# A change to a kernel

A Trainium2 kernel in raw Bass. Each change is traced through the code before it is run; then its result is given, and at the end why.

## The inputs

From the reference program:

~~~python
kernel_name = 'mk_sandwich_d1_jaxref_r4_7a4c79'
_drawn_inputs = setup_inputs
def setup_inputs(seed: int=0):
    np.random.seed(seed)
    _w = jnp.asarray
    def _L0_attn_setup():
        import jax, jax.numpy as jnp
        import numpy as np
        B, N, D = (8, 256, 256)
        H = 16
        HD = D // H
        key = jax.random.key(seed)
        ks = jax.random.split(key, 5)
        s = 0.02
        return {'x': jax.random.normal(ks[0], (B, N, D), dtype=jnp.float32), 'w_attn': jax.random.normal(ks[1], (D, 3 * D), dtype=jnp.float32) * s, 'b_attn': jnp.zeros((3 * D,), dtype=jnp.float32), 'w_proj': jax.random.normal(ks[2], (D, D), dtype=jnp.float32) * s, 'b_proj': jnp.zeros((D,), dtype=jnp.float32)}
    _L0_attn_in = _L0_attn_setup()
    def _L0_ffn_setup():
        import jax, jax.numpy as jnp
        import numpy as np
        D_IN, D_HID = (256, 1024)
        def _ternary(key, shape):
            return jax.random.randint(key, shape, -1, 2).astype(jnp.float32)
        def _tlin(x, w, s):
            return jnp.einsum('bsi,oi->bso', x, w) * s
        key = jax.random.key(seed)
        ks = jax.random.split(key, 12)
        inv = lambda fan: 1.0 / np.sqrt(fan).astype(np.float32)
        return {'x': jax.random.normal(ks[0], (4, 512, D_IN), dtype=jnp.float32), 'w1_w': _ternary(ks[1], (D_HID, D_IN)), 'w1_s': jax.random.uniform(ks[2], (D_HID,), dtype=jnp.float32) * inv(D_IN), 'w2_w': _ternary(ks[3], (D_HID, D_IN)), 'w2_s': jax.random.uniform(ks[4], (D_HID,), dtype=jnp.float32) * inv(D_IN), 'h1_w': _ternary(ks[5], (D_HID, D_HID)), 'h1_s': jax.random.uniform(ks[6], (D_HID,), dtype=jnp.float32) * inv(D_HID), 'h2_w': _ternary(ks[7], (D_HID, D_HID)), 'h2_s': jax.random.uniform(ks[8], (D_HID,), dtype=jnp.float32) * inv(D_HID), 'w3_w': _ternary(ks[9], (D_IN, D_HID)), 'w3_s': jax.random.uniform(ks[10], (D_IN,), dtype=jnp.float32) * inv(D_HID)}
    _L0_ffn_in = _L0_ffn_setup()
    _d = {'L0_attn_x': _L0_attn_in['x'], 'L0_attn_w_attn': _L0_attn_in['w_attn'], 'L0_attn_b_attn': _L0_attn_in['b_attn'], 'L0_attn_w_proj': _L0_attn_in['w_proj'], 'L0_attn_b_proj': _L0_attn_in['b_proj'], 'L0_ffn_w1_w': _L0_ffn_in['w1_w'], 'L0_ffn_w1_s': _L0_ffn_in['w1_s'], 'L0_ffn_w2_w': _L0_ffn_in['w2_w'], 'L0_ffn_w2_s': _L0_ffn_in['w2_s'], 'L0_ffn_h1_w': _L0_ffn_in['h1_w'], 'L0_ffn_h1_s': _L0_ffn_in['h1_s'], 'L0_ffn_h2_w': _L0_ffn_in['h2_w'], 'L0_ffn_h2_s': _L0_ffn_in['h2_s'], 'L0_ffn_w3_w': _L0_ffn_in['w3_w'], 'L0_ffn_w3_s': _L0_ffn_in['w3_s']}
    _x0 = _d['L0_attn_x']
    _d['L0_attn_x'] = jax.random.normal(jax.random.fold_in(jax.random.key(seed), 1), (1, 4096, 256), dtype=_x0.dtype)
    del _x0
    return _d
def setup_inputs(seed=0):
    import zlib
    import numpy as np
    out = dict(_drawn_inputs(seed))
    spreads = {'L0_attn_b_attn': (0.0, 0.1), 'L0_attn_b_proj': (0.0, 0.1)}
    factors = {}
    for name, (base, spread) in spreads.items():
        noise = np.random.default_rng([zlib.crc32(name.encode()), seed]).standard_normal(out[name].shape)
        drawn = base * np.exp(spread * noise) if base else spread * noise
        out[name] = jnp.asarray(drawn.astype(out[name].dtype))
    for name, factor in factors.items():
        out[name] = (out[name] * factor).astype(out[name].dtype)
    return out
~~~

## The kernel

This version passes the check below. Parts that the changes do not touch are left out, as marked.

~~~python
from contextlib import ExitStack
import concourse.bass as bass
from concourse import mybir
F32 = mybir.dt.float32
BF = mybir.dt.bfloat16
FR = mybir.dt.float32r
I32 = mybir.dt.int32
ALU = mybir.AluOpType
ACT = mybir.ActivationFunctionType
AX = mybir.AxisListType
T = 4096
D = 256
H = 16
HD = 16
F = 1024
CW = 512
NC = T // CW
GH = 4
NG = H // GH
SLOTS = 4
PBN = 8
STB = [0, 1, 2]
MXB = [3, 4, 5]
OUB = [6, 7]
MARGIN = 3
NEG = -1.0e30
EPS = 1e-5
KPART = [0, 0, 1, 0, 2, 1]
QPART = [0, 1, 0, 2, 0, 1]
ROWS = 96
# ... lines 31 to 34 left out
class Program:
# ... lines 36 to 38 left out
    def put(self, engine, make, wait=(), inc=None, general=False):
        wait = [w for w in wait if w is not None]
        step = None
        if inc is not None:
            step = 16 if engine == "sync" or isinstance(make, Dma) else 1
            inc.n += step
        self.queues[engine].append((make, wait, inc, step, general))
        return (inc, inc.n) if inc is not None else None
    def branch(self, flag, ready):
# ... lines 48 to 50 left out
        queue = self.queues[engine]
# ... lines 52 to 63 left out
    def emit(self, e, queue, reached):
        for make, wait, inc, step, _ in queue:
            for sem, value in wait:
                if reached.get(id(sem), 0) < value:
# ... lines 68 to 70 left out
            if inc is not None:
                ins.then_inc(inc.handle, step)
class Dma:
    def __init__(self, dst, src):
        self.dst, self.src = (a.bitcast(F32) if a.dtype == FR else a for a in (dst, src))
    def __call__(self, e):
        return e.dma_start(self.dst, self.src)
def build(nc, x, w_attn, b_attn, b_qk, w_proj, b_proj, w1t, w1_s, w2t, w2_s, h1t, h1_s, h2t, h2_s,
          w3t, w3_s, ident, out):
    scr = nc.dram_tensor("qk_parts", (3, 2 * D, T), BF, kind="Internal").ap()
    mscr = nc.dram_tensor("row_max", (NG * NC, 3, GH * CW), BF, kind="Internal").ap()
    oscr = nc.dram_tensor("attn_out", (D, T), F32, kind="Internal").ap()
    dscr = nc.dram_tensor("attn_den", (H, T), F32, kind="Internal").ap()
    ctx = ExitStack()
    with ctx:
        def sb(name, shape, dt=F32):
            return ctx.enter_context(nc.sbuf_tensor(name, shape, dt))
        def sem(name):
            return Count(ctx.enter_context(nc.semaphore(name)))
        base = -(-nc.sbuf_base // 32) * 32
        sb("area", [128, 18432 + 16384 + 8192 + 8704])
        def at(name, first, n, dt=F32):
            return nc.alloc_sbuf_tensor_at(name, [128, n], dt, offset=base + 4 * first)
        A0, A1, A2, A3 = 0, 18432, 18432 + 16384, 18432 + 16384 + 8192
        r4 = at("r4", A0, 18432)
        r1 = at("r1", A1, 16384)
        r2 = at("r2", A2, 8192)
        V = at("V", A3, 8704)[:, :].rearrange("p (t h d) -> p t h d", t=T // 128, h=H)
        wres = at("wres", A0, 14336, FR)
        tail = at("tail", A0 + 14336, 3072)
# ... lines 101 to 110 left out
        flag = sb("flag", [1, 1])
        idf = sb("idf", [128, 128])
        idb = sb("idb", [128, 128], BF)
        mask_q = sb("mask_q", [128, 128], BF)
        mask_k = sb("mask_k", [128, 128], BF)
        wa = r2[:, 4096:5632].rearrange("p (k n) -> p k n", k=2)
        ba = sb("ba", [128, 4])
        bv = sb("bv", [128, D])
        stats = sb("stats", [128, 4, 6])
        mv = sb("mv", [128, 4, 2])
        ve = sb("ve", [128, 4])
        rstd = sb("rstd", [128, 4])
        half = sb("half", [128, 4])
# ... lines 124 to 127 left out
        ps = ctx.enter_context(nc.psum_tensor("ps", [128, 8, 512], F32))
        KS = r1[:, :].bitcast(BF).rearrange("p (b h t) -> p b h t", b=2, h=GH)
        QS = r2[:, 0:4096].bitcast(BF).rearrange("p (s h t) -> p s h t", s=SLOTS, h=GH)
        PB = r2[:, 4096:8192].rearrange("p (n t) -> p n t", n=PBN)
        P = Program()
        put = P.put
# ... lines 134 to 136 left out
        t_id = put("sync", Dma(idf[:, :], ident), inc=s_id)
# ... lines 138 to 140 left out
        t_w = put("sync", Dma(bv[:, :], b_attn[2 * D:3 * D].rearrange("(a n) -> a n", a=1)
                              .to_broadcast([128, D])), inc=s_w)
# ... lines 143 to 148 left out
        t_c = put("vector", lambda e: e.tensor_copy(idb[:, :], idf[:, :]), [t_id], s_c)
# ... lines 150 to 158 left out
        s_st = sem("s_st")
        s_pw = sem("s_pw")
        def norm_scale(tiles, ready):
            for i, a in enumerate(tiles):
                t = put("vector", lambda e, i=i, a=a: e.bn_stats(stats[:, i, :], a), ready, s_st)
            for i in range(4):
                t1 = put("vector", lambda e, i=i: e.bn_aggr(mv[:, i, :], stats[:, i, :]), [t], s_st)
            t2 = put("vector", lambda e: e.tensor_scalar(ve[:, :], mv[:, :, 0:2].rearrange(
                "p i c -> p c i")[:, 1, :], EPS, None, ALU.add), [t1], s_st)
            return put("gpsimd", lambda e: e.tensor_tensor(rstd[:, :], ve[:, :], half[:, :],
                       ALU.pow), [t2], s_pw)
        def cut(buf):
            o = buf * 9216
            v = r4[:, o:o + 9216]
            return dict(
                X=v[:, 0:1024].rearrange("p (i d) -> p i d", i=4),
                XT=v[:, 1024:2048].rearrange("p (k t) -> p k t", k=2),
                T0=v[:, 2048:4096].rearrange("p (f t) -> p f t", f=4),
                R=v[:, 4096:6144].rearrange("p (f t) -> p f t", f=4),
                TP=[v[:, 6144 + 1024 * i:7168 + 1024 * i].bitcast(BF)
                    .rearrange("p (f t) -> p f t", f=4) for i in range(3)])
        bufs = [cut(0), cut(1)]
        s_x = [sem("s_x0"), sem("s_x1")]
        s_xn = sem("s_xn")
        s_tr = sem("s_tr")
        s_xt = sem("s_xt")
        s_qk = sem("s_qk")
        s_t0 = sem("s_t0")
        s_pt = sem("s_pt")
        s_v = sem("s_v")
        s_ve = sem("s_ve")
        s_scr = sem("s_scr")
        s_ksl = [sem(f"s_k{g}") for g in range(NG)]
        s_ql = [sem(f"s_q{s}") for s in range(SLOTS)]
        xn_done, parts_done, scr_done, xt_done, t_pv = {}, {}, {}, {}, {}
        bank_free = [t_c] * 8
        scr_sems = [sem("s_scr0"), sem("s_scr1")]
        xload = {}
        def load_x(c):
            b = bufs[c % 2]
            xload[c] = put("sync", Dma(b["X"], x[c * CW:(c + 1) * CW, :].rearrange(
                "(i p) d -> p i d", p=128)), [xn_free.get(c - 2)], s_x[c % 2])
        xn_free = {}
        def load_k(g, c, wait):
            last = None
            for i in range(6):
                last = put("sync", Dma(
                    KS[16 * i:16 * i + 16, g % 2, :, c * CW:(c + 1) * CW],
                    scr[KPART[i], D + 64 * g:D + 64 * g + 64, c * CW:(c + 1) * CW].rearrange(
                        "(h d) t -> d h t", d=HD)), wait, s_ksl[g])
            return last
        kload = {}
        load_x(0)
        load_x(1)
        for c in range(NC):
            b = bufs[c % 2]
            t_r = norm_scale([b["X"][:, i, :] for i in range(4)], [xload[c]])
            for i in range(4):
                t_xn = put("vector", lambda e, b=b, i=i: e.tensor_scalar(
                    b["X"][:, i, :], b["X"][:, i, :], mv[:, i, 0:1], rstd[:, i:i + 1],
                    ALU.subtract, ALU.mult), [t_r], s_xn)
            for k in range(2):
                for i in range(4):
                    t_tr = put("tensor", lambda e, b=b, k=k, i=i: e.transpose(
                        ps[:, k, 128 * i:128 * i + 128], b["X"][:, i, 128 * k:128 * k + 128],
                        idf[:, :]), [t_xn, bank_free[k], t_id], s_tr)
            xn_free[c] = t_tr
            for k in range(2):
                t_xt = put("scalar", lambda e, b=b, k=k: e.copy(b["XT"][:, k, :], ps[:, k, :]),
                           [t_tr, t_pv.get(c - 2)], s_xt)
                bank_free[k] = t_xt
            if c + 2 < NC:
                load_x(c + 2)
            for f in range(4):
                for k in range(2):
                    t_qk = put("tensor", lambda e, b=b, f=f, k=k: e.matmul(
                        ps[:, 2 + f % 2, :], wa[:, k, 128 * f:128 * f + 128], b["XT"][:, k, :],
                        start=(k == 0), stop=(k == 1)), [t_xt, t_w, bank_free[2 + f % 2]],
                        s_qk if k else None)
                t_t0 = put("scalar", lambda e, b=b, f=f: e.activation(
                    b["T0"][:, f, :], ps[:, 2 + f % 2, :], ACT.Identity, bias=ba[:, f:f + 1]),
                    [t_qk, parts_done.get(c - 2)], s_t0)
                bank_free[2 + f % 2] = t_t0
                put("vector", lambda e, b=b, f=f: e.tensor_copy(
                    b["TP"][0][:, f, :], b["T0"][:, f, :]), [t_t0, scr_done.get(c - 2)], s_pt)
            for i in range(4):
                for k in range(2):
                    t_v = put("tensor", lambda e, b=b, i=i, k=k: e.matmul(
                        ps[:, 4 + i % 2, 0:D], b["XT"][:, k, 128 * i:128 * i + 128],
                        wa[:, k, 2 * D:3 * D], start=(k == 0), stop=(k == 1)),
                        [bank_free[4 + i % 2]], s_v if k else None)
                bank_free[4 + i % 2] = put("vector", lambda e, c=c, i=i: e.tensor_tensor(
                    V[:, 4 * c + i, :, 0:HD], ps[:, 4 + i % 2, 0:D].rearrange(
                        "p (h d) -> p h d", h=H), bv[:, :].rearrange("p (h d) -> p h d", h=H),
                    ALU.add), [t_v, t_w], s_ve)
            t_pv[c] = t_v
            t_a = (s_pt, s_pt.n)
            for f in range(4):
                t_b = put("vector", lambda e, b=b, f=f: e.tensor_tensor(
                    b["R"][:, f, :], b["T0"][:, f, :], b["TP"][0][:, f, :], ALU.subtract),
                    [t_a], s_pt)
            for f in range(4):
                t_d = put("vector", lambda e, b=b, f=f: e.tensor_copy(
                    b["TP"][1][:, f, :], b["R"][:, f, :]), [t_b], s_pt)
            for f in range(4):
                parts_done[c] = put("vector", lambda e, b=b, f=f: e.tensor_tensor(
                    b["TP"][2][:, f, :], b["R"][:, f, :], b["TP"][1][:, f, :], ALU.subtract),
                    [t_d], s_pt)
            for i in range(3):
                scr_done[c] = put("sync", Dma(
                    scr[i].rearrange("(f p) t -> p f t", p=128)[:, :, c * CW:(c + 1) * CW],
                    b["TP"][i]), [t_a, parts_done[c]], scr_sems[c % 2])
            kload[0, c] = (0, [scr_done[c]])
        for g in range(2):
            for c in range(NC):
                t_k = load_k(g, c, [scr_done[c]])
            kload[g] = t_k
        units = []
        for g in range(NG):
            order = range(NC) if g % 2 == 0 else range(NC - 1, -1, -1)
            units += [(g, c) for c in order]
        s_ap = sem("s_ap")
        s_mx = sem("s_mx")
        s_mt = sem("s_mt")
# ... lines 283 to 287 left out
        s_pv = sem("s_pv")
        s_oc = sem("s_oc")
        s_os = [sem("s_os0"), sem("s_os1")]
        OB = tail[:, 1024:2048].rearrange("p (b t) -> p b t", b=2)
        qload, mload, st_done, os_done = {}, {}, {}, {}
        ms_done, mw_done = {}, {}
        ap_free = [bank_free[b] for b in MXB]
        st_free = [bank_free[b] for b in STB]
        pb_free = [None] * PBN
        o_free = [t_c, t_c]
        npiece = 0
        scr_all = [scr_done[NC - 2], scr_done[NC - 1]]
        def load_q(u):
            g, c = units[u]
            s = u % SLOTS
            for i in range(6):
                qload[u] = put("sync", Dma(
                    QS[16 * i:16 * i + 16, s, :, :],
                    scr[QPART[i], 64 * g:64 * g + 64, c * CW:(c + 1) * CW].rearrange(
                        "(h d) t -> d h t", d=HD)), [*scr_all, st_done.get(u - SLOTS)], s_ql[s])
        def piece(u, h, qt, k):
            nonlocal npiece
            g, c = units[u]
            b = npiece % len(MXB)
            npiece += 1
            n = CW if k < c else 128 * (qt + 1)
            bank = ps[:, MXB[b], :]
            lhs = QS[0:ROWS, u % SLOTS, h, 128 * qt:128 * qt + 128]
            rhs = KS[0:ROWS, g % 2, h, CW * k:CW * k + n]
            diag = k == c
            t = put("tensor", lambda e: e.matmul(bank[:, 0:n], lhs, rhs, start=True,
                    stop=not diag), [ap_free[b], qload[u], kload[g], *scr_all],
                    None if diag else s_ap)
            if diag:
                t = put("tensor", lambda e: e.matmul(bank[:, n - 128:n], idb[:, :], mask_q[:, :],
                        start=False, stop=True), [t_mask, t_c], s_ap)
            dst = mp[:, u % 2, 4 * h + qt, k:k + 1]
            ap_free[b] = put("vector", lambda e: e.tensor_reduce(dst, bank[:, 0:n], AX.X, ALU.max),
                             [t], s_mx)
        def row_max(u):
            nonlocal npiece
            g, c = units[u]
            b = npiece % len(MXB)
            npiece += 1
            bank = ps[:, MXB[b], :]
            t = put("vector", lambda e: e.tensor_reduce(mm[:, :], mp[:, u % 2, :, 0:c + 1], AX.X,
                    ALU.max), [(s_mx, s_mx.n), (s_mt, s_mt.n)], s_ms)
            t = put("tensor", lambda e: e.transpose(bank[0:16, 0:128], mm[:, :], idf[:, :]),
                    [t, ap_free[b]], s_mt)
            t = put("vector", lambda e: e.tensor_scalar(m1[:, 0, :], bank[0:16, 0:128], -1.0, None,
                    ALU.mult), [t, mw_done.get(u - 1)], s_ms)
            t = put("vector", lambda e: e.scalar_tensor_tensor(
                out=mr[:, :], in0=bank[0:16, 0:128], scalar=-1.0, in1=m1[:, 0, :], op0=ALU.mult,
                op1=ALU.subtract), [t], s_ms)
            ap_free[b] = t
            t = put("vector", lambda e: e.tensor_copy(m1[:, 1, :], mr[:, :]), [t], s_ms)
            t = put("vector", lambda e: e.tensor_tensor(m1[:, 2, :], mr[:, :], m1[:, 1, :],
                    ALU.subtract), [t], s_ms)
            mw_done[u] = put("sync", Dma(mscr[u].rearrange("i (p q) -> p i q", q=128), m1[:, :, :]),
                             [t], s_mw[u % 2])
            s = u % SLOTS
            mload[u] = put("sync", Dma(QS[ROWS:ROWS + 3, s, :, :].rearrange("i h t -> i (h t)"),
                           mscr[u]), [mw_done[u], st_done.get(u - SLOTS)], s_mr[s])
        nst = 0
        def scores(u, kt, h):
            nonlocal nst
            g, c = units[u]
            off = 128 * max(0, kt - 4 * c)
            b = nst % len(STB)
            pb = nst % PBN
            nst += 1
            bank = ps[:, STB[b], :]
            diag = kt >= 4 * c
            lhs = KS[0:ROWS + 3, g % 2, h, 128 * kt:128 * kt + 128]
            rhs = QS[0:ROWS + 3, u % SLOTS, h, off:CW]
            t = put("tensor", lambda e: e.matmul(bank[:, off:CW], lhs, rhs, start=True,
                    stop=not diag), [st_free[b], mload[u], qload[u], kload[g]],
                    None if diag else s_sT)
            if diag:
                t = put("tensor", lambda e: e.matmul(bank[:, off:off + 128], idb[:, :],
                        mask_k[:, :], start=False, stop=True), [t_mask], s_sT)
            st_done[u] = t
            st_free[b] = put("scalar", lambda e: e.activation(PB[:, pb, off:CW], bank[:, off:CW],
                             ACT.Exp, scale=HD ** -0.5), [t, pb_free[pb]], s_ex)
            return st_free[b], pb
        def values(u, kt, done):
            g, c = units[u]
            off = 128 * max(0, kt - 4 * c)
            o = ps[:, OUB[u % 2], :]
            for h in range(GH):
                ex, pb = done[h]
                t = put("tensor", lambda e, h=h, pb=pb: e.matmul(
                    o[32 * h:32 * h + HD + 1, off:CW], V[:, kt, GH * g + h, :],
                    PB[:, pb, off:CW], start=(kt == 0), stop=(kt == 4 * c + 3),
                    tile_position=(0, 32 * h)), [done[-1][0], o_free[u % 2]],
                    s_pv if h == 3 else None)
            for ex, pb in done:
                pb_free[pb] = t
            return t
        def flush(u, t):
            g, c = units[u]
            ob = OB[:, u % 2, :]
            t = put("scalar", lambda e: e.copy(ob, ps[:, OUB[u % 2], :]),
                    [t, *os_done.get(u - 2, [])], s_oc)
            o_free[u % 2] = t
            for h in range(GH):
                put("sync", Dma(oscr[16 * (GH * g + h):16 * (GH * g + h) + 16,
                                     c * CW:(c + 1) * CW], ob[32 * h:32 * h + 16, :]),
                    [t], s_os[u % 2])
                z = put("sync", Dma(dscr[GH * g + h:GH * g + h + 1, c * CW:(c + 1) * CW],
                                    ob[32 * h + 16:32 * h + 17, :]), [t], s_os[u % 2])
            os_done[u] = [z]
        def row_max_pieces():
            for u, (g, c) in enumerate(units):
                for h in range(GH):
                    for qt in range(4):
                        for k in range(c + 1):
                            piece(u, h, qt, k)
                            if (h, qt, k) == (GH - 1, 3, c):
                                row_max(u)
                            yield
# ... lines 409 to 413 left out
        WP = tail[:, 0:512].rearrange("p (k n) -> p k n", k=2)
        S1 = tail[:, 512:520]
        S2 = tail[:, 520:528]
        G1 = tail[:, 528:536]
        G2 = tail[:, 536:544]
        STG = [tail[:, 2048 + 512 * i:2560 + 512 * i] for i in range(2)]
        LO = wst[:, 0:512]
        HI = wst[:, 512:1024]
        h2hi = nc.dram_tensor("h2_hi", (F, F), F32, kind="Internal").ap()
        lows = {n: nc.dram_tensor(f"low_{n}", shape, F32, kind="Internal").ap()
# ... lines 424 to 429 left out
        s_wd = sem("s_wd")
        s_we = sem("s_we")
        s_wl = sem("s_wl")
        free4 = [*scr_all, parts_done[NC - 1], (s_tr, s_tr.n), t_pv[NC - 1]]
        def split_weights():
            n = 0
            abs_done, lo_out, hi_out = {}, None, None
            put("sync", Dma(WP, w_proj.rearrange("(k p) n -> p k n", p=128)), free4, s_wl)
            for dst, src in ((S1, w1_s), (S2, w2_s), (G1, h1_s), (G2, h2_s)):
                put("sync", Dma(dst, src), free4, s_wl)
            for name, src, res in (("w1", w1t, W1), ("w2", w2t, W2), ("h1", h1t, H1),
                                   ("h2", h2t, None), ("w3", w3t, W3)):
                K, N = src.shape
                kk, nn = max(1, 512 // N), min(512, N)
                for k in range(0, K // 128, kk):
                    for j in range(0, N, nn):
                        def part(a):
                            return a.rearrange("(k p) n -> p k n", p=128)[:, k:k + kk, j:j + nn]
                        def flat(a):
                            return a.rearrange("p (k n) -> p k n", k=kk)
                        stage = STG[n % 2]
                        hi = flat(HI) if res is None else res[:, k:k + kk, j:j + nn]
                        t = put("sync", Dma(flat(stage), part(src)),
                                [*free4, abs_done.get(n - 2)], s_wx[n % 2])
                        yield
                        th = put("scalar", lambda e, hi=hi, st=stage: e.copy(hi, flat(st)),
                                 [t, *free4, hi_out if res is None else None], s_wh)
                        yield
                        tl = put("gpsimd", lambda e, hi=hi, st=stage: e.tensor_tensor(
                            flat(LO), flat(st), hi, ALU.subtract), [th, lo_out, (s_wa, s_wa.n)], s_wb)
                        lo_out = put("sync", Dma(part(lows[name]), flat(LO)), [tl], s_wd)
                        if res is None:
                            hi_out = put("sync", Dma(part(h2hi), flat(HI)), [th], s_we)
                        yield
                        abs_done[n] = put("scalar", lambda e, n=n, st=stage: e.activation(
                            st, LO, ACT.Abs, accum_out=acc[:, n:n + 1]), [tl], s_wa)
                        n += 1
                        yield
            self_done.extend([abs_done[n - 1], lo_out, hi_out])
# ... lines 469 to 471 left out
        begin = [sum(length[:u]) for u in range(len(units))]
        def wanted(t):
            return sum(4 * n * min(max((t - (b - n - MARGIN)) / n, 0), 1)
                       for b, n in zip(begin, length))
        for u in range(min(SLOTS, len(units))):
            load_q(u)
        pieces = row_max_pieces()
        queued = step = 0
        late = None
        for u in range(len(units)):
            if u and u + SLOTS - 1 < len(units):
                load_q(u + SLOTS - 1)
            if u % NC == 0 and 2 <= u // NC + 1 < NG:
                for c in range(NC):
                    kload[u // NC + 1] = load_k(u // NC + 1, c, [st_done[u - 1], *scr_all])
            for kt in range(length[u]):
                while queued < wanted(step):
                    next(pieces, None)
                    queued += 1
                goal = wanted(step + 1)
                done = []
                for h in range(GH):
                    done.append(scores(u, kt, h))
                    while queued < goal - (3 - h) * (goal - wanted(step)) / 4:
                        next(pieces, None)
                        queued += 1
                if late is not None:
                    t_last = values(*late)
                    if late[1] == length[late[0]] - 1:
                        flush(late[0], t_last)
                late = (u, kt, done)
                step += 1
                if step > 24 and step % 2:
                    next(split, None)
        for _ in split:
            pass
# ... lines 508 to 510 left out
        attn = [*os_done[u_last - 1], *os_done[u_last]]
        pe_end = t_last
        XX = [late3[:, 1024 * b:1024 + 1024 * b].rearrange("p (i d) -> p i d", i=4)
              for b in range(2)]
        YY = late3[:, 2048:3072].rearrange("p (i d) -> p i d", i=4)
        OT = late3[:, 3072:4096].rearrange("p (k t) -> p k t", k=2)
        ZZ = late3[:, 3072:4096].rearrange("p (i d) -> p i d", i=4)
        BP = late3[:, 4096:4352]
        S3 = late3[:, 4352:4608]
        DN = tail[:, 1024:2048].rearrange("p (k t) -> p k t", k=2)
        SG = [tail[:, 2048 + 512 * b:2560 + 512 * b] for b in range(2)]
        XT = [[xtr[:, 2048 * b + 1024 * i:2048 * b + 1024 * i + 1024].rearrange(
            "p (k t) -> p k t", k=2) for i in range(2)] for b in range(2)]
        HA = [har[:, 4096 * i:4096 * i + 4096].rearrange("p (k t) -> p k t", k=8) for i in range(2)]
        HB = [hbr[:, 4096 * i:4096 * i + 4096].rearrange("p (k t) -> p k t", k=8) for i in range(2)]
        WL = wlr[:, :]
        for dst, src in ((BP, b_proj), (S3, w3_s)):
# ... lines 528 to 551 left out
        s_in = [sem("s_in0"), sem("s_in1")]
# ... lines 553 to 565 left out
        s_out = [sem("s_o0"), sem("s_o1")]
        last_exp = (s_ex, s_ex.n)
        fin = (s_oc, s_oc.n)
        bank = {b: [last_exp, fin, *ap_free, pe_end] for b in range(8)}
        on_done, pj_done, y_free, t3_done, l1_done, out_done = {}, {}, {}, {}, {}, {}
        ot_free = [pe_end]
        in_done = {}
        def load_in(c):
            for k in range(2):
# ... lines 575 to 577 left out
                for h in range(8):
                    put("sync", Dma(DN[16 * h:16 * h + 16, k, :],
                                    dscr[8 * k + h:8 * k + h + 1, c * CW:(c + 1) * CW]
                                    .to_broadcast([16, CW])), [on_done.get(c - 1)], s_in[c % 2])
            in_done[c] = put("sync", Dma(XX[c % 2], x[c * CW:(c + 1) * CW, :].rearrange(
                "(i p) d -> p i d", p=128)), [out_done.get(c - 2)], s_in[c % 2])
        def front_a(c):
            X, Y = XX[c % 2], YY
            t = put("vector", lambda e: e.reciprocal(DN, DN), [in_done[c]], s_on)
            on_done[c] = t = put("vector", lambda e: e.tensor_tensor(OT, OT, DN, ALU.mult), [t], s_on)
            for i in range(4):
                b = 4 + i % 2
                for k in range(2):
                    tp = put("tensor", lambda e, b=b, i=i, k=k: e.matmul(
                        ps[:, b, 0:D], OT[:, k, 128 * i:128 * i + 128], WP[:, k, :],
                        start=(k == 0), stop=(k == 1)), [t, t_wl, *bank[b]], s_pj if k else None)
                ty = put("vector", lambda e, b=b, i=i: e.tensor_tensor(
                    Y[:, i, :], ps[:, b, 0:D], BP, ALU.add), [tp, t3_done.get(c - 1)], s_y)
                bank[b] = [ty]
            pj_done[c] = tp
            tr = norm_scale([Y[:, i, :] for i in range(4)], [ty])
            for i in range(4):
                t = put("vector", lambda e, i=i: e.tensor_scalar(
                    Y[:, i, :], Y[:, i, :], mv[:, i, 0:1], rstd[:, i:i + 1], ALU.subtract,
                    ALU.mult), [tr], s_y)
            t = put("vector", lambda e: e.tensor_tensor(X, X, Y, ALU.add), [t], s_x1)
            tr = norm_scale([X[:, i, :] for i in range(4)], [t])
            for i in range(4):
                t = put("vector", lambda e, i=i: e.tensor_scalar(
                    Y[:, i, :], X[:, i, :], mv[:, i, 0:1], rstd[:, i:i + 1], ALU.subtract,
                    ALU.mult), [tr], s_y)
            y_free[c] = t
# ... lines 610 to 628 left out
        def product(name, W, m, src, nk, wait):
# ... lines 630 to 634 left out
            for k in range(nk):
                put("tensor", lambda e, k=k: e.matmul(ps[:, b, :], W[:, k, ms], src[0][:, k, :],
                    start=(k == 0), stop=False), [*wait(k), *bank[b]])
                tw = put("tensor", lambda e, k=k: e.matmul(ps[:, b, :], low[:, k, :],
                         src[0][:, k, :], start=False, stop=False), [tl],
# ... lines 640 to 643 left out
            return b, t
        def two_parts(a, dst, m, wait):
            th = put("vector", lambda e: e.tensor_copy(dst[0][:, m, :], a), wait, s_sp)
            return put("vector", lambda e: e.tensor_tensor(dst[1][:, m, :], a, dst[0][:, m, :],
                       ALU.subtract), [th], s_sp)
        nsg = 0
        def layer1(c):
# ... lines 651 to 667 left out
            return done
        def layer(name, W, S, src, dst, ready, free, s):
            nonlocal nsg
            done = []
# ... lines 672 to 681 left out
        def layer4(c, ready):
            X = XX[c % 2]
# ... lines 684 to 748 left out
def kernel(**inputs):
# ... lines 750 to 771 left out
    args = [nc.dram_tensor(k, v.shape, mb.dt.from_np(v.dtype), kind="ExternalInput").ap()
            for k, v in arrays.items()]
    out = nc.dram_tensor("out_0", (T, D), F32, kind="ExternalOutput").ap()
# ... lines 775 to 778 left out
~~~

## The check

Each version is built for the chip and then run in the instruction-level simulator with its race detector on. The run must end, and the outputs must be finite and agree with the reference within bounds. A version can fail by a data race, a semaphore race, a deadlock, NaN or inf, wrong values, a read of memory that it has not written, or a refusal by the build. The simulator fills memory that was never written with NaN and refuses most reads of bytes that still belong to an earlier tile. The race detector takes semaphore waits and drains, with what follows from them, as order. Queue order serves between TensorE's matmuls and transposes, except in the row-tile case below; on another engine it does not order a compute instruction's write after an earlier compute instruction's read, whatever the distance. It also counts as data races, when nothing orders them, two engines on one PSUM bank and 32-partition quadrant, reads included; two matmuls from different row tiles of one tiling mode into one bank and quadrant; and two Pool instructions in which different Q7 cores both read or both write the same 16 partitions, the cores being counted from each operand's start partition. A wait on an engine's compute instruction covers its earlier compute instructions. Most reads of SBUF or PSUM bytes last written under another tensor's name are refused, padding included.

## Change 1, to the kernel above

~~~diff
--- before.py
+++ after.py
@@ -22,6 +22,7 @@
 STB = [0, 1, 2]
 MXB = [3, 4, 5]
 OUB = [6, 7]
+PAHEAD = 2
 MARGIN = 3
 NEG = -1.0e30
 EPS = 1e-5
@@ -113,7 +114,7 @@
         idb = sb("idb", [128, 128], BF)
         mask_q = sb("mask_q", [128, 128], BF)
         mask_k = sb("mask_k", [128, 128], BF)
-        wa = r2[:, 4096:5632].rearrange("p (k n) -> p k n", k=2)
+        wa = r4[:, 14336:15872].rearrange("p (k n) -> p k n", k=2)
         ba = sb("ba", [128, 4])
         bv = sb("bv", [128, D])
         stats = sb("stats", [128, 4, 6])
@@ -168,14 +169,12 @@
             return put("gpsimd", lambda e: e.tensor_tensor(rstd[:, :], ve[:, :], half[:, :],
                        ALU.pow), [t2], s_pw)
         def cut(buf):
-            o = buf * 9216
-            v = r4[:, o:o + 9216]
+            v = r4[:, 7168 * buf:7168 * buf + 7168]
             return dict(
                 X=v[:, 0:1024].rearrange("p (i d) -> p i d", i=4),
                 XT=v[:, 1024:2048].rearrange("p (k t) -> p k t", k=2),
                 T0=v[:, 2048:4096].rearrange("p (f t) -> p f t", f=4),
-                R=v[:, 4096:6144].rearrange("p (f t) -> p f t", f=4),
-                TP=[v[:, 6144 + 1024 * i:7168 + 1024 * i].bitcast(BF)
+                TP=[v[:, 4096 + 1024 * i:5120 + 1024 * i].bitcast(BF)
                     .rearrange("p (f t) -> p f t", f=4) for i in range(3)])
         bufs = [cut(0), cut(1)]
         s_x = [sem("s_x0"), sem("s_x1")]
@@ -187,92 +186,133 @@
         s_pt = sem("s_pt")
         s_v = sem("s_v")
         s_ve = sem("s_ve")
-        s_scr = sem("s_scr")
         s_ksl = [sem(f"s_k{g}") for g in range(NG)]
         s_ql = [sem(f"s_q{s}") for s in range(SLOTS)]
-        xn_done, parts_done, scr_done, xt_done, t_pv = {}, {}, {}, {}, {}
-        bank_free = [t_c] * 8
+        parts_done, scr_done, t_pv, v_done, xn_free, xt_done = {}, {}, {}, {}, {}, {}
         scr_sems = [sem("s_scr0"), sem("s_scr1")]
-        xload = {}
+        xload, kload = {}, {}
+        ring_free = [t_c] * len(MXB)
+        taken = 0
+        def take():
+            nonlocal taken
+            r = taken % len(MXB)
+            taken += 1
+            return r, ps[:, MXB[r], :]
         def load_x(c):
             b = bufs[c % 2]
             xload[c] = put("sync", Dma(b["X"], x[c * CW:(c + 1) * CW, :].rearrange(
                 "(i p) d -> p i d", p=128)), [xn_free.get(c - 2)], s_x[c % 2])
-        xn_free = {}
         def load_k(g, c, wait):
-            last = None
             for i in range(6):
-                last = put("sync", Dma(
+                kload[g, c] = put("sync", Dma(
                     KS[16 * i:16 * i + 16, g % 2, :, c * CW:(c + 1) * CW],
                     scr[KPART[i], D + 64 * g:D + 64 * g + 64, c * CW:(c + 1) * CW].rearrange(
                         "(h d) t -> d h t", d=HD)), wait, s_ksl[g])
-            return last
-        kload = {}
-        load_x(0)
-        load_x(1)
-        for c in range(NC):
+        def turned_input(c):
             b = bufs[c % 2]
-            t_r = norm_scale([b["X"][:, i, :] for i in range(4)], [xload[c]])
             for i in range(4):
-                t_xn = put("vector", lambda e, b=b, i=i: e.tensor_scalar(
+                t = put("vector", lambda e, i=i: e.bn_stats(stats[:, i, :], b["X"][:, i, :]),
+                        [xload[c]], s_st)
+                yield
+            for i in range(4):
+                t1 = put("vector", lambda e, i=i: e.bn_aggr(mv[:, i, :], stats[:, i, :]), [t], s_st)
+            yield
+            t2 = put("vector", lambda e: e.tensor_scalar(ve[:, :], mv[:, :, 0:2].rearrange(
+                "p i c -> p c i")[:, 1, :], EPS, None, ALU.add), [t1], s_st)
+            t_r = put("gpsimd", lambda e: e.tensor_tensor(rstd[:, :], ve[:, :], half[:, :],
+                      ALU.pow), [t2], s_pw)
+            for _ in range(3):
+                yield
+            for i in range(4):
+                t_xn = put("vector", lambda e, i=i: e.tensor_scalar(
                     b["X"][:, i, :], b["X"][:, i, :], mv[:, i, 0:1], rstd[:, i:i + 1],
                     ALU.subtract, ALU.mult), [t_r], s_xn)
+                yield
             for k in range(2):
+                r, bank = take()
                 for i in range(4):
-                    t_tr = put("tensor", lambda e, b=b, k=k, i=i: e.transpose(
-                        ps[:, k, 128 * i:128 * i + 128], b["X"][:, i, 128 * k:128 * k + 128],
-                        idf[:, :]), [t_xn, bank_free[k], t_id], s_tr)
+                    t_tr = put("tensor", lambda e, k=k, i=i, bank=bank: e.transpose(
+                        bank[:, 128 * i:128 * i + 128], b["X"][:, i, 128 * k:128 * k + 128],
+                        idf[:, :]), [t_xn, ring_free[r], t_id], s_tr)
+                xt_done[c] = ring_free[r] = put("scalar", lambda e, k=k, bank=bank: e.copy(
+                    b["XT"][:, k, :], bank), [t_tr, t_pv.get(c - 2)], s_xt)
+                yield
             xn_free[c] = t_tr
-            for k in range(2):
-                t_xt = put("scalar", lambda e, b=b, k=k: e.copy(b["XT"][:, k, :], ps[:, k, :]),
-                           [t_tr, t_pv.get(c - 2)], s_xt)
-                bank_free[k] = t_xt
             if c + 2 < NC:
                 load_x(c + 2)
-            for f in range(4):
-                for k in range(2):
-                    t_qk = put("tensor", lambda e, b=b, f=f, k=k: e.matmul(
-                        ps[:, 2 + f % 2, :], wa[:, k, 128 * f:128 * f + 128], b["XT"][:, k, :],
-                        start=(k == 0), stop=(k == 1)), [t_xt, t_w, bank_free[2 + f % 2]],
-                        s_qk if k else None)
-                t_t0 = put("scalar", lambda e, b=b, f=f: e.activation(
-                    b["T0"][:, f, :], ps[:, 2 + f % 2, :], ACT.Identity, bias=ba[:, f:f + 1]),
-                    [t_qk, parts_done.get(c - 2)], s_t0)
-                bank_free[2 + f % 2] = t_t0
-                put("vector", lambda e, b=b, f=f: e.tensor_copy(
-                    b["TP"][0][:, f, :], b["T0"][:, f, :]), [t_t0, scr_done.get(c - 2)], s_pt)
-            for i in range(4):
-                for k in range(2):
-                    t_v = put("tensor", lambda e, b=b, i=i, k=k: e.matmul(
-                        ps[:, 4 + i % 2, 0:D], b["XT"][:, k, 128 * i:128 * i + 128],
-                        wa[:, k, 2 * D:3 * D], start=(k == 0), stop=(k == 1)),
-                        [bank_free[4 + i % 2]], s_v if k else None)
-                bank_free[4 + i % 2] = put("vector", lambda e, c=c, i=i: e.tensor_tensor(
-                    V[:, 4 * c + i, :, 0:HD], ps[:, 4 + i % 2, 0:D].rearrange(
-                        "p (h d) -> p h d", h=H), bv[:, :].rearrange("p (h d) -> p h d", h=H),
-                    ALU.add), [t_v, t_w], s_ve)
-            t_pv[c] = t_v
-            t_a = (s_pt, s_pt.n)
-            for f in range(4):
-                t_b = put("vector", lambda e, b=b, f=f: e.tensor_tensor(
-                    b["R"][:, f, :], b["T0"][:, f, :], b["TP"][0][:, f, :], ALU.subtract),
-                    [t_a], s_pt)
-            for f in range(4):
-                t_d = put("vector", lambda e, b=b, f=f: e.tensor_copy(
-                    b["TP"][1][:, f, :], b["R"][:, f, :]), [t_b], s_pt)
-            for f in range(4):
-                parts_done[c] = put("vector", lambda e, b=b, f=f: e.tensor_tensor(
-                    b["TP"][2][:, f, :], b["R"][:, f, :], b["TP"][1][:, f, :], ALU.subtract),
-                    [t_d], s_pt)
+        def projections(c):
+            b = bufs[c % 2]
+            t0, t1, t2, t3 = {}, {}, {}, {}
+            for n in range(8):
+                if n < 4:
+                    r, bank = take()
+                    for k in range(2):
+                        t = put("tensor", lambda e, f=n, k=k, bank=bank: e.matmul(
+                            bank, wa[:, k, 128 * f:128 * f + 128], b["XT"][:, k, :],
+                            start=(k == 0), stop=(k == 1)), [xt_done[c], t_w, ring_free[r]],
+                            s_qk if k else None)
+                    t0[n] = ring_free[r] = put("scalar", lambda e, f=n, bank=bank: e.activation(
+                        b["T0"][:, f, :], bank, ACT.Identity, bias=ba[:, f:f + 1]),
+                        [t, parts_done.get(c - 2)], s_t0)
+                    yield
+                if 4 <= n and n % 2 == 0:
+                    r, bank = take()
+                    for i in (n - 4, n - 3):
+                        half_bank = bank[:, 256 * (i % 2):256 * (i % 2) + 256]
+                        for k in range(2):
+                            t = put("tensor", lambda e, i=i, k=k, o=half_bank: e.matmul(
+                                o, b["XT"][:, k, 128 * i:128 * i + 128], wa[:, k, 2 * D:3 * D],
+                                start=(k == 0), stop=(k == 1)), [ring_free[r]],
+                                s_v if k else None)
+                    for i in (n - 4, n - 3):
+                        v_done[c] = put("vector", lambda e, i=i, o=bank[
+                            :, 256 * (i % 2):256 * (i % 2) + 256]: e.tensor_tensor(
+                            V[:, 4 * c + i, :, 0:HD], o.rearrange("p (h d) -> p h d", h=H),
+                            bv[:, :].rearrange("p (h d) -> p h d", h=H), ALU.add), [t, t_w], s_ve)
+                    ring_free[r] = v_done[c]
+                    t_pv[c] = t
+                    yield
+                if 1 <= n < 5:
+                    f = n - 1
+                    t1[f] = put("vector", lambda e, f=f: e.tensor_copy(
+                        b["TP"][0][:, f, :], b["T0"][:, f, :]), [t0[f], scr_done.get(c - 2)], s_pt)
+                    yield
+                if 2 <= n < 6:
+                    f = n - 2
+                    t2[f] = put("vector", lambda e, f=f: e.tensor_tensor(
+                        b["T0"][:, f, :], b["T0"][:, f, :], b["TP"][0][:, f, :], ALU.subtract),
+                        [t1[f]], s_pt)
+                    yield
+                if 3 <= n < 7:
+                    f = n - 3
+                    t3[f] = put("vector", lambda e, f=f: e.tensor_copy(
+                        b["TP"][1][:, f, :], b["T0"][:, f, :]), [t2[f]], s_pt)
+                    yield
+                if 4 <= n < 8:
+                    f = n - 4
+                    parts_done[c] = put("vector", lambda e, f=f: e.tensor_tensor(
+                        b["TP"][2][:, f, :], b["T0"][:, f, :], b["TP"][1][:, f, :], ALU.subtract),
+                        [t3[f]], s_pt)
+                    yield
             for i in range(3):
                 scr_done[c] = put("sync", Dma(
                     scr[i].rearrange("(f p) t -> p f t", p=128)[:, :, c * CW:(c + 1) * CW],
-                    b["TP"][i]), [t_a, parts_done[c]], scr_sems[c % 2])
-            kload[0, c] = (0, [scr_done[c]])
-        for g in range(2):
+                    b["TP"][i]), [parts_done[c]], scr_sems[c % 2])
+            load_k(0, c, [scr_done[c]])
+            load_q(c)
+            load_k(1, c, [scr_done[c]])
+        def inputs():
+            yield from turned_input(0)
             for c in range(NC):
-                t_k = load_k(g, c, [scr_done[c]])
-            kload[g] = t_k
+                ahead = turned_input(c + 1) if c + 1 < NC else iter(())
+                for _ in projections(c):
+                    yield
+                    next(ahead, None)
+                for _ in ahead:
+                    yield
+                yield "chunk"
+        load_x(0)
+        load_x(1)
         units = []
         for g in range(NG):
             order = range(NC) if g % 2 == 0 else range(NC - 1, -1, -1)
@@ -288,15 +328,12 @@
         s_pv = sem("s_pv")
         s_oc = sem("s_oc")
         s_os = [sem("s_os0"), sem("s_os1")]
-        OB = tail[:, 1024:2048].rearrange("p (b t) -> p b t", b=2)
+        OB = tail[:, 2048:3072].rearrange("p (b t) -> p b t", b=2)
         qload, mload, st_done, os_done = {}, {}, {}, {}
         ms_done, mw_done = {}, {}
-        ap_free = [bank_free[b] for b in MXB]
-        st_free = [bank_free[b] for b in STB]
+        st_free = [t_c for b in STB]
         pb_free = [None] * PBN
         o_free = [t_c, t_c]
-        npiece = 0
-        scr_all = [scr_done[NC - 2], scr_done[NC - 1]]
         def load_q(u):
             g, c = units[u]
             s = u % SLOTS
@@ -304,42 +341,36 @@
                 qload[u] = put("sync", Dma(
                     QS[16 * i:16 * i + 16, s, :, :],
                     scr[QPART[i], 64 * g:64 * g + 64, c * CW:(c + 1) * CW].rearrange(
-                        "(h d) t -> d h t", d=HD)), [*scr_all, st_done.get(u - SLOTS)], s_ql[s])
+                        "(h d) t -> d h t", d=HD)), [scr_done[c], st_done.get(u - SLOTS)], s_ql[s])
         def piece(u, h, qt, k):
-            nonlocal npiece
             g, c = units[u]
-            b = npiece % len(MXB)
-            npiece += 1
             n = CW if k < c else 128 * (qt + 1)
-            bank = ps[:, MXB[b], :]
+            b, bank = take()
             lhs = QS[0:ROWS, u % SLOTS, h, 128 * qt:128 * qt + 128]
             rhs = KS[0:ROWS, g % 2, h, CW * k:CW * k + n]
             diag = k == c
             t = put("tensor", lambda e: e.matmul(bank[:, 0:n], lhs, rhs, start=True,
-                    stop=not diag), [ap_free[b], qload[u], kload[g], *scr_all],
+                    stop=not diag), [ring_free[b], qload[u], kload[g, k]],
                     None if diag else s_ap)
             if diag:
                 t = put("tensor", lambda e: e.matmul(bank[:, n - 128:n], idb[:, :], mask_q[:, :],
                         start=False, stop=True), [t_mask, t_c], s_ap)
             dst = mp[:, u % 2, 4 * h + qt, k:k + 1]
-            ap_free[b] = put("vector", lambda e: e.tensor_reduce(dst, bank[:, 0:n], AX.X, ALU.max),
+            ring_free[b] = put("vector", lambda e: e.tensor_reduce(dst, bank[:, 0:n], AX.X, ALU.max),
                              [t], s_mx)
         def row_max(u):
-            nonlocal npiece
             g, c = units[u]
-            b = npiece % len(MXB)
-            npiece += 1
-            bank = ps[:, MXB[b], :]
+            b, bank = take()
             t = put("vector", lambda e: e.tensor_reduce(mm[:, :], mp[:, u % 2, :, 0:c + 1], AX.X,
                     ALU.max), [(s_mx, s_mx.n), (s_mt, s_mt.n)], s_ms)
             t = put("tensor", lambda e: e.transpose(bank[0:16, 0:128], mm[:, :], idf[:, :]),
-                    [t, ap_free[b]], s_mt)
+                    [t, ring_free[b]], s_mt)
             t = put("vector", lambda e: e.tensor_scalar(m1[:, 0, :], bank[0:16, 0:128], -1.0, None,
                     ALU.mult), [t, mw_done.get(u - 1)], s_ms)
             t = put("vector", lambda e: e.scalar_tensor_tensor(
                 out=mr[:, :], in0=bank[0:16, 0:128], scalar=-1.0, in1=m1[:, 0, :], op0=ALU.mult,
                 op1=ALU.subtract), [t], s_ms)
-            ap_free[b] = t
+            ring_free[b] = t
             t = put("vector", lambda e: e.tensor_copy(m1[:, 1, :], mr[:, :]), [t], s_ms)
             t = put("vector", lambda e: e.tensor_tensor(m1[:, 2, :], mr[:, :], m1[:, 1, :],
                     ALU.subtract), [t], s_ms)
@@ -361,7 +392,7 @@
             lhs = KS[0:ROWS + 3, g % 2, h, 128 * kt:128 * kt + 128]
             rhs = QS[0:ROWS + 3, u % SLOTS, h, off:CW]
             t = put("tensor", lambda e: e.matmul(bank[:, off:CW], lhs, rhs, start=True,
-                    stop=not diag), [st_free[b], mload[u], qload[u], kload[g]],
+                    stop=not diag), [st_free[b], mload[u], qload[u], kload[g, kt // 4]],
                     None if diag else s_sT)
             if diag:
                 t = put("tensor", lambda e: e.matmul(bank[:, off:off + 128], idb[:, :],
@@ -379,7 +410,7 @@
                 t = put("tensor", lambda e, h=h, pb=pb: e.matmul(
                     o[32 * h:32 * h + HD + 1, off:CW], V[:, kt, GH * g + h, :],
                     PB[:, pb, off:CW], start=(kt == 0), stop=(kt == 4 * c + 3),
-                    tile_position=(0, 32 * h)), [done[-1][0], o_free[u % 2]],
+                    tile_position=(0, 32 * h)), [done[-1][0], o_free[u % 2], v_done[kt // 4]],
                     s_pv if h == 3 else None)
             for ex, pb in done:
                 pb_free[pb] = t
@@ -416,7 +447,7 @@
         S2 = tail[:, 520:528]
         G1 = tail[:, 528:536]
         G2 = tail[:, 536:544]
-        STG = [tail[:, 2048 + 512 * i:2560 + 512 * i] for i in range(2)]
+        STG = [tail[:, 1024 + 512 * i:1536 + 512 * i] for i in range(2)]
         LO = wst[:, 0:512]
         HI = wst[:, 512:1024]
         h2hi = nc.dram_tensor("h2_hi", (F, F), F32, kind="Internal").ap()
@@ -430,8 +461,9 @@
         s_wd = sem("s_wd")
         s_we = sem("s_we")
         s_wl = sem("s_wl")
-        free4 = [*scr_all, parts_done[NC - 1], (s_tr, s_tr.n), t_pv[NC - 1]]
         def split_weights():
+            free4 = [scr_done[NC - 2], scr_done[NC - 1], parts_done[NC - 1], (s_tr, s_tr.n),
+                     t_pv[NC - 1]]
             n = 0
             abs_done, lo_out, hi_out = {}, None, None
             put("sync", Dma(WP, w_proj.rearrange("(k p) n -> p k n", p=128)), free4, s_wl)
@@ -473,35 +505,56 @@
         def wanted(t):
             return sum(4 * n * min(max((t - (b - n - MARGIN)) / n, 0), 1)
                        for b, n in zip(begin, length))
-        for u in range(min(SLOTS, len(units))):
-            load_q(u)
         pieces = row_max_pieces()
-        queued = step = 0
+        chunks = inputs()
+        ends = [-15, -10] + [2 * c * c - 2 * c - 7 - PAHEAD for c in range(2, NC)]
+        per = 60
+        chunk = in_chunk = queued = 0
+        def advance(upto):
+            nonlocal chunk, in_chunk, queued
+            t = min(advance.at, upto)
+            while True:
+                while chunk < NC:
+                    first = ends[chunk - 1] if chunk else -40
+                    if in_chunk >= per * (t - first) / (ends[chunk] - first) and t < ends[chunk]:
+                        break
+                    if next(chunks) == "chunk":
+                        chunk, in_chunk = chunk + 1, 0
+                    else:
+                        in_chunk += 1
+                while queued < wanted(t):
+                    next(pieces)
+                    queued += 1
+                if t >= upto:
+                    break
+                t = min(t + 0.1, upto)
+            advance.at = t
+        advance.at = -40
+        step = 0
         late = None
+        unloaded = []
         for u in range(len(units)):
-            if u and u + SLOTS - 1 < len(units):
-                load_q(u + SLOTS - 1)
-            if u % NC == 0 and 2 <= u // NC + 1 < NG:
-                for c in range(NC):
-                    kload[u // NC + 1] = load_k(u // NC + 1, c, [st_done[u - 1], *scr_all])
+            if u and NC <= u + SLOTS - 1 < len(units):
+                unloaded.append(u + SLOTS - 1)
             for kt in range(length[u]):
-                while queued < wanted(step):
-                    next(pieces, None)
-                    queued += 1
-                goal = wanted(step + 1)
+                while unloaded and chunk == NC:
+                    load_q(unloaded.pop(0))
+                advance(step)
+                g = u // NC + 1
+                k = step - begin[NC * (g - 1)]
+                if 2 <= g < NG and k % 8 == 0 and k < 8 * NC:
+                    load_k(g, k // 8, [st_done[NC * (g - 1) - 1]])
                 done = []
                 for h in range(GH):
                     done.append(scores(u, kt, h))
-                    while queued < goal - (3 - h) * (goal - wanted(step)) / 4:
-                        next(pieces, None)
-                        queued += 1
+                    advance(step + (h + 1) / 4)
                 if late is not None:
                     t_last = values(*late)
                     if late[1] == length[late[0]] - 1:
                         flush(late[0], t_last)
                 late = (u, kt, done)
                 step += 1
-                if step > 24 and step % 2:
+                if step > 84 and step % 2:
                     next(split, None)
         for _ in split:
             pass
@@ -517,8 +570,8 @@
         ZZ = late3[:, 3072:4096].rearrange("p (i d) -> p i d", i=4)
         BP = late3[:, 4096:4352]
         S3 = late3[:, 4352:4608]
-        DN = tail[:, 1024:2048].rearrange("p (k t) -> p k t", k=2)
-        SG = [tail[:, 2048 + 512 * b:2560 + 512 * b] for b in range(2)]
+        DN = tail[:, 2048:3072].rearrange("p (k t) -> p k t", k=2)
+        SG = [tail[:, 1024 + 512 * b:1536 + 512 * b] for b in range(2)]
         XT = [[xtr[:, 2048 * b + 1024 * i:2048 * b + 1024 * i + 1024].rearrange(
             "p (k t) -> p k t", k=2) for i in range(2)] for b in range(2)]
         HA = [har[:, 4096 * i:4096 * i + 4096].rearrange("p (k t) -> p k t", k=8) for i in range(2)]
@@ -566,7 +619,7 @@
         s_out = [sem("s_o0"), sem("s_o1")]
         last_exp = (s_ex, s_ex.n)
         fin = (s_oc, s_oc.n)
-        bank = {b: [last_exp, fin, *ap_free, pe_end] for b in range(8)}
+        bank = {b: [last_exp, fin, *ring_free, pe_end] for b in range(8)}
         on_done, pj_done, y_free, t3_done, l1_done, out_done = {}, {}, {}, {}, {}, {}
         ot_free = [pe_end]
         in_done = {}
@@ -578,7 +631,7 @@
                 for h in range(8):
                     put("sync", Dma(DN[16 * h:16 * h + 16, k, :],
                                     dscr[8 * k + h:8 * k + h + 1, c * CW:(c + 1) * CW]
-                                    .to_broadcast([16, CW])), [on_done.get(c - 1)], s_in[c % 2])
+                                    .to_broadcast([16, CW])), [*attn, on_done.get(c - 1)], s_in[c % 2])
             in_done[c] = put("sync", Dma(XX[c % 2], x[c * CW:(c + 1) * CW, :].rearrange(
                 "(i p) d -> p i d", p=128)), [out_done.get(c - 2)], s_in[c % 2])
         def front_a(c):
~~~

### Trace

1. The diff, hunk by hunk.
 - `PAHEAD = 2` is new.
 - `wa` moves from `r2` to `r4[:, 14336:15872]`.
 - `cut` shrinks to 7168 words per buffer; `R` disappears and `T0` is reused in place.
 - Phase 1 becomes the generators `turned_input`, `projections` and `inputs`. They share the ring `take()` over banks 3, 4, 5. `kload` is keyed `[g, c]`, still on `s_ksl[g]`.
 - `OB` goes to `tail[:, 2048:3072]`. `st_free` becomes `t_c`. `load_q` waits on `scr_done[c]` in place of `*scr_all`.
 - `piece` and `row_max` use the ring. `piece` waits on `kload[g, k]`, `scores` on `kload[g, kt // 4]`, `values` adds `v_done[kt // 4]`.
 - `STG` moves to `tail[:, 1024:2048]`; `free4` is formed inside `split_weights`.
 - The main loop gains `advance`; K loads for g of 2 or more are spread out; the split starts after step 84.
 - `DN` and `SG` swap places, `bank` uses `ring_free`, and the DN loads gain `*attn`.

2. Layout. Buffer 0 of `cut` takes `r4` words 0-7167 and buffer 1 takes 7168-14335. `TP` ends at 4096 + 3072 = 7168. `wa` takes 14336-15871. `tail` starts at A0 + 14336, so `OB` is `r4` words 16384-17407, clear of `wa`. `WP`, `S1` to `G2` and `STG` do overlap `wa`. Their writes carry `free4`, whose `t_pv[NC - 1]` is the last projection matmul reading `wa`. The overlap is ordered. `PB` in `r2` no longer shares with `wa`.

3. Is `T0` safe in place? For each f the order is copy to `TP[0]`, subtract into `T0` waiting `t1[f]`, copy to `TP[1]` waiting `t2[f]`, subtract waiting `t3[f]`. The next scalar write of that buffer waits `parts_done.get(c - 2)`. The store waits `parts_done[c]`, which covers the earlier `TP` writes on VectorE. This closes.

4. Are `stats`, `mv`, `ve` and `rstd` safe when chunk c+1 overlaps chunk c? `t_xn` waits `t_r`, so VectorE has waited past the reads of `stats` and `ve`. `bn_aggr` of c+1 is the fifth step of `ahead`. By then `t1[0]` has waited `t0[0]`, which follows the transposes and therefore `t_xn` of chunk c. The reads of `mv` and `rstd` are finished.

5. PSUM. Each `take()` is matched by `ring_free[r]` before reuse. The two V halves share a bank, and the second `start` follows the first half's finished group, so the lost bits cost nothing. Both VectorE reads wait for the last matmul `t`. No engine reads while TensorE writes.

6. Schedule. `ends` is -15, -10, -5, 3, 15, 31, 51, 75. Taking `length` as 4(c+1), which agrees with 16(c+1) pieces per unit (its line is left out), the unit windows open at -7, -7, -3, 5, 17, 33, 53, 77. Chunk c ends at least two steps before its unit, so `qload[c]` and `kload[0, c]` exist as keys. `load_q(4)` at about 7 finds `st_done[0]` final (steps 0-3), and `load_q(7)` at about 60 finds `st_done[3]` (24-39). No slot wait is lost.

7. Can a wait on `kload[g, c]` be met by other increments? In `load_k`, six DMAs per chunk use `s_ksl[g]`, 16 each: `kload[0, 0]` is 96, `kload[0, 1]` is 192, the last is 768. Before the change the only awaited value was 768, which needs every increment. Now `piece` waits on `kload[g, k]`, so 96, 192 and so on are awaited separately.

8. For 96 to mean chunk 0, chunk 1's DMAs must not increment before the first six have landed. Their wait is `[scr_done[1]]`. That follows `parts_done[1]`, the projections of chunk 1 and its input. None of these waits on `s_ksl[0]`. The earliest instruction that does is unit 0's first piece, put at about t = -7, after chunk 1 ended, by -10, with its loads already put. So nothing orders the load of chunk 1 after completion of the load of chunk 0.

9. Does queue order on `sync` close it? The Trainium skill's DMA page states that completion is not FIFO per issuing engine, and that two DMAs in flight on one semaphore can fill the count of the earlier one. The check likewise takes waits and drains as order. So five DMAs of chunk 0 plus one of chunk 1 also reach 96, and the matmul of piece (0, 0, 0, 0) could read `KS` rows not yet loaded. The DMAs within one chunk are not the trouble, since only their total is awaited; the next chunk is.

10. Could later chunks be ordered by luck? Chunk 3 ends at about -2, after unit 0's pieces; a VectorE reduction of such a piece stands before later `parts_done`, which would order those loads. That helps later chunks and does not reach the pair 0 and 1. Group 1 is worse: `load_k(1, c)` goes out for all eight chunks while unit 8's pieces, the first readers of `kload[1, k]`, come at about 144 - 35 = 109. The values 96 to 672 on `s_ksl[1]` are therefore awaited with no order among the increments. Groups 2 and 3 wait only on the same `st_done[NC * (g - 1) - 1]` for every chunk, which gives no order between chunks either.

11. Contrast with the other rings. `scr_sems[c % 2]` is safe, because the store of c+2 follows the `TP[0]` write that waits `scr_done.get(c - 2)`. `s_x[c % 2]` is ordered through `xn_free`. `s_ql[s]` is ordered through `st_done.get(u - SLOTS)`, since the scores of that unit waited its `qload`. Only `s_ksl` lacks such a link.

12. Remaining places. `values` waits `v_done[kt // 4]`, which closes V. `load_k` for g = 2 waits `st_done[7]`, and the earlier pieces reading that half precede those scores through `mload`. `DN` now shares the `OB` words and carries `*attn`, while `SG` takes the `STG` words; the writes of `SG` are left out. No cycle of waits shows on `sync`.

13. Weighing: layout, PSUM and slot reuse close. The fault expected to be met first is the partial wait on `s_ksl[g]`, present on every schedule as an unordered set of increments. The possible stale `KS` read is its consequence. The forecast is a semaphore race.

Verdict before the run: it fails with a semaphore race (chance of passing: 9 in 100).

### Result

The version passed the check.

## Why change 1 passed

A near version failed with a data race:

~~~text
RaceCondition: Single-core race (core 0)
WRITE(r4_49) without proper synchronization with prior op READ(tail_54) that updates s_os0 to 16, but this WRITE only waited on s_os0 >= 0. The prior op is SDMA packets on HWDGE queue of SP (qSPDynamicHW) engines 0,1,2,3,4,5,6,7,8,9,10,11,12,13,14,15 (#99 on engine 0).
Prior Instruction I-182 :  SP DMACopy wait:S[s_oc]>=1 out=[dt.float32@attn_out_set:[[4096, 16], [1, 512]]] in=[dt.float32@tail_54_set+1024:[[3072, 16], [1, 512]]] queue=qSPDynamicHW mode=Copy oob_is_err=True cce_op=AluOpType.bypass single_packet=False ant_dge_precooked=True  update:S[s_os0]+=16
[cut]
~~~

From that version to this one (the hunks that bear on the fault; 4 others are left out):

~~~diff
--- before.py
+++ after.py
@@ -115,5 +115,5 @@
         mask_q = sb("mask_q", [128, 128], BF)
         mask_k = sb("mask_k", [128, 128], BF)
-        wa = r4[:, 16384:17920].rearrange("p (k n) -> p k n", k=2)
+        wa = r4[:, 14336:15872].rearrange("p (k n) -> p k n", k=2)
         ba = sb("ba", [128, 4])
         bv = sb("bv", [128, D])
@@ -178,5 +178,4 @@
                     .rearrange("p (f t) -> p f t", f=4) for i in range(3)])
         bufs = [cut(0), cut(1)]
-        RR = r4[:, 14336:16384].rearrange("p (f t) -> p f t", f=4)
         s_x = [sem("s_x0"), sem("s_x1")]
         s_xn = sem("s_xn")
@@ -282,5 +281,5 @@
                     f = n - 2
                     t2[f] = put("vector", lambda e, f=f: e.tensor_tensor(
-                        RR[:, f, :], b["T0"][:, f, :], b["TP"][0][:, f, :], ALU.subtract),
+                        b["T0"][:, f, :], b["T0"][:, f, :], b["TP"][0][:, f, :], ALU.subtract),
                         [t1[f]], s_pt)
                     yield
@@ -330,5 +329,5 @@
         s_oc = sem("s_oc")
         s_os = [sem("s_os0"), sem("s_os1")]
-        OB = tail[:, 1024:2048].rearrange("p (b t) -> p b t", b=2)
+        OB = tail[:, 2048:3072].rearrange("p (b t) -> p b t", b=2)
         qload, mload, st_done, os_done = {}, {}, {}, {}
         ms_done, mw_done = {}, {}
~~~

The change lets phase 1 run beside attention, so `r4` and `tail`, which share words, are now live together. The passing kernel started attention after all of phase 1, and its pieces waited on `scr_all`.

The place most easily broken is `OB`. `flush(0, …)` fills it and its stores read it while later chunks are still being projected. Here `cut` ends at word 14335, `wa` takes 14336-15871, and `OB = tail[:, 2048:3072]` takes 16384-17407. The residual is written in place in `b["T0"][:, f, :]`. No phase-1 write reaches `OB`.

The near version had `RR = r4[:, 14336:16384]` and `OB = tail[:, 1024:2048]`, which is 15360-16383. I-182 reads `tail_54` at +1024 into the start of `attn_out`: unit 0, words 15360-15871, exactly `RR[:, 2, :]`. Of the printed `r4` slices of the near version only `RR` covers those words, so the unordered `WRITE(r4_49)` is a later chunk's VectorE subtract into that slice. It waited on `s_os0 >= 0` only, which is no wait. The message gives the rule: a write over bytes that a DMA reads must be ordered after that read, here by a wait on that DMA's semaphore.

The shared `s_ksl[g]` drew no report. How the checker treats it is an inference, since no printed rule covers it fully.

The trace in hindsight. Step 8 is the first wrong one: "nothing orders the load of chunk 1 after completion of the load of chunk 0". The wait it names, `[scr_done[1]]`, is on a store put on `sync` behind chunk 0's loads. By the DMA page a DMA's increment lands only after every earlier write of the same SDMA engine, and these loads and stores each use all 16 engines, so chunk 0's loads have landed by then. Step 9 looks at queue order alone and misses this wait. Step 10 repeats the error for group 1, whose loads carry the same wait, and step 11 does so in "Only `s_ksl` lacks such a link". The loads of groups 2 and 3 carry no such wait of their own. The counts 96 and 768 are right, and so is the page's hazard: two DMAs in flight on one semaphore can fill the earlier one's count. What also went unchecked is whether the checker reports increments from one queue as unordered.

Every `load_k` DMA is issued by `put("sync", …)`, with 16 leading on both sides. The check's text also says "A wait on an engine's compute instruction covers its earlier compute instructions." That sentence is about compute instructions and does not cover these DMAs. Step 13 forecast a report from what was at most a hazard by the page. On a chip this version was not run.

Steps 2 and 3 did close the real memory risk, and the schedule numbers of step 6 recount correctly.

To carry over. When a change overlaps two phases that alias one SBUF area, list in words each buffer live in both and check that none written by one is still read by the other's DMAs. Keep a hazard stated by the DMA page apart from a forecast of what this checker reports for DMAs of one queue on one semaphore.
